# A change to a kernel

A Trainium2 kernel in Tile for eight cores. Each change is traced through the code before it is run; then its result is given, and at the end why.

## The inputs

From the reference program:

~~~python
kernel_name = 'mk_macaron_d1_jaxref_r8_beb9ea'
_drawn_inputs = setup_float32
def setup_float32(seed: int=0):
    np.random.seed(seed)
    _w = jnp.asarray
    def _L0_attn_setup():
        import jax, jax.numpy as jnp
        import numpy as np
        D_MODEL = 128
        N_HEAD = 16
        HEAD_DIM = D_MODEL // N_HEAD
        EPS = 1e-06
        B, T = (4, 128)
        def _eml(x, agg, eps=EPS):
            return jnp.log(jnp.abs(x) + eps) - jnp.log(agg + eps)
        def _split_heads(t):
            b, s, _ = t.shape
            return t.reshape(b, s, N_HEAD, HEAD_DIM).transpose(0, 2, 1, 3)
        key = jax.random.key(0)
        k0, k1, k2, k3 = jax.random.split(key, 4)
        x = jax.random.normal(k0, (B, T, D_MODEL), dtype=jnp.float32)
        bound = 0.1 / np.sqrt(D_MODEL)
        w_qkv = jax.random.uniform(k1, (3 * D_MODEL, D_MODEL), jnp.float32, -bound, bound)
        w_ky = jax.random.uniform(k2, (D_MODEL, D_MODEL), jnp.float32, -bound, bound)
        w_proj = jax.random.uniform(k3, (D_MODEL, D_MODEL), jnp.float32, -bound, bound)
        return {'x': x, 'w_qkv': w_qkv, 'w_ky': w_ky, 'w_proj': w_proj}
    _L0_attn_in = _L0_attn_setup()
    def _L0_ffn_setup():
        import jax, jax.numpy as jnp
        import numpy as np
        S, N, D, F, E = (256, 8, 128, 512, 8)
        STD = 0.02
        key = jax.random.key(0)
        ks = jax.random.split(key, 5)
        x = jax.random.normal(ks[0], (S, N, D), dtype=jnp.float32)
        Wg = jax.random.normal(ks[1], (E, D), dtype=jnp.float32) * STD
        W1 = jax.random.normal(ks[2], (E, F, D), dtype=jnp.float32) * STD
        b1 = jnp.zeros((E, F), dtype=jnp.float32)
        W2 = jax.random.normal(ks[3], (E, D, F), dtype=jnp.float32) * STD
        b2 = jnp.zeros((E, D), dtype=jnp.float32)
        return {'x': x, 'Wg': Wg, 'W1': W1, 'b1': b1, 'W2': W2, 'b2': b2}
    _L0_ffn_in = _L0_ffn_setup()
    _d = {'L0_attn_x': _L0_attn_in['x'], 'L0_attn_w_qkv': _L0_attn_in['w_qkv'], 'L0_attn_w_ky': _L0_attn_in['w_ky'], 'L0_attn_w_proj': _L0_attn_in['w_proj'], 'L0_ffn_Wg': _L0_ffn_in['Wg'], 'L0_ffn_W1': _L0_ffn_in['W1'], 'L0_ffn_b1': _L0_ffn_in['b1'], 'L0_ffn_W2': _L0_ffn_in['W2'], 'L0_ffn_b2': _L0_ffn_in['b2']}
    _x0 = _d['L0_attn_x']
    _d['L0_attn_x'] = jax.random.normal(jax.random.fold_in(jax.random.key(0), 1), (4, 512, 128), dtype=_x0.dtype)
    del _x0
    return _d
def setup_float32(seed=0):
    import zlib
    import numpy as np
    out = dict(_drawn_inputs(seed))
    spreads = {'L0_ffn_b1': (0.0, 0.8), 'L0_ffn_b2': (0.0, 0.457)}
    factors = {'L0_attn_w_qkv': 8.0,
     'L0_attn_w_ky': 8.0,
     'L0_attn_w_proj': 8.0,
     'L0_ffn_Wg': 2.965,
     'L0_ffn_W1': 5.925,
     'L0_ffn_W2': 5.367}
    for name, (base, spread) in spreads.items():
        noise = np.random.default_rng([zlib.crc32(name.encode()), seed]).standard_normal(out[name].shape)
        drawn = base * np.exp(spread * noise) if base else spread * noise
        out[name] = jnp.asarray(drawn.astype(out[name].dtype))
    for name, factor in factors.items():
        out[name] = (out[name] * factor).astype(out[name].dtype)
    return out
def setup_inputs():
    return {k: jnp.asarray(v).astype(jnp.bfloat16) for k, v in setup_float32(0).items()}
~~~

## The kernel

This version passes the check below. Parts that the changes do not touch are left out, as marked.

~~~python
import math
from concourse import mybir, bass
from concourse.libnrt import get_dma_mask_from_physical, logical_to_physical_core_id, PhysicalAddress
AF = mybir.ActivationFunctionType
ALU = mybir.AluOpType
AX = mybir.AxisListType
PSUM = bass.MemoryType.PSUM
BF = mybir.dt.bfloat16
F16 = mybir.dt.float16
F32 = mybir.dt.float32
I32 = mybir.dt.int32
U32 = mybir.dt.uint32
ET = mybir.EngineType
EPS = 1e-6
CM = 96
C1, C2 = 64, 80
def input_shard_spec():
    return {
        "L0_attn_x": (("core_a", "core_b"), "hbm", None),
        "L0_attn_w_ky": ("hbm", None),
# ... lines 21 to 26 left out
def peer(arm, r):
    ph = phys(arm, r)
    pa = PhysicalAddress.from_phys(ph)
    return dict(pid=pa.pnc, routing_id=arm.pa.rid, dma_engine_mask=get_dma_mask_from_physical(arm.pa.phys, ph))
# ... lines 31 to 40 left out
ABS.110 LN.102 PV.100 ABS.111 LN.110 PV.102 NA LN.111 PV.110 PV.111 NB
# ... lines 42 to 45 left out
def kernel(tc, ins, outs):
    nc = tc.nc
    with tc.sbuf_pool(name="cst", bufs=1) as cst, tc.sbuf_pool(name="wk", bufs=2) as wk, \
# ... lines 49 to 51 left out
        body(tc, nc, ins, outs, cst, wk, eb, gbp, pp, pp1)
def body(tc, nc, ins, outs, cst, wk, eb, gbp, pp, pp1):
    x = ins["L0_attn_x"]
    out = outs[0]
    ve, ac, te, gp = nc.vector, nc.scalar, nc.tensor, nc.gpsimd
    def big():
        return pp.tile([128, 2, 512], F32, name="big")
    def bank(n):
        return pp1.tile([128, 512], F32, name=n)
    W1 = cst.tile([128, 8, 512], BF, name="W1")
    W2 = cst.tile([128, 8, 512], BF, name="W2")
    xall = cst.tile([128, 2, 256], BF, name="xall")
    oall = cst.tile([128, 2, 2, 64], BF, name="oall")
    every = cst.tile([128, 8, 256], BF, name="every")
    w1n = cst.tile([128, 4, 128], BF, name="w1n")
    nc.sync.dma_start(out=w1n[:], in_=ins["L0_ffn_W1"][0].rearrange("(f c) d -> f c d", c=4))
    xb = cst.tile([128, 2, 128], BF, name="xb")
    nc.scalar.dma_start(out=xb[:], in_=x[0].rearrange("(p t) d -> p t d", t=2))
    ac.preload_act_table_set("natural_log_exp_and_others")
    wgn = cst.tile([8, 128], BF, name="wgn")
    nc.sync.dma_start(out=wgn[:], in_=ins["L0_ffn_Wg"][:, :])
    w2n = cst.tile([128, 512], BF, name="w2n")
    nc.sync.dma_start(out=w2n[:], in_=ins["L0_ffn_W2"][0])
    b1z = cst.tile([128, 512], BF, name="b1z")
    ysb = cst.tile([128, 8, 128], BF, name="ysb")
    b2z = cst.tile([8, 128], BF, name="b2z")
    wpn = cst.tile([128, 128], BF, name="wpn")
    wqn = cst.tile([64, 4, 128], BF, name="wqn")
    dif = cst.tile([128, 128], F32, name="dif")
    gp.iota(dif[:], pattern=[[1, 128]], base=0, channel_multiplier=-1, allow_small_or_imprecise_dtypes=True)
    ones = cst.tile([128, 256], BF, name="ones")
    ve.memset(ones[:], 1.0)
    ident = cst.tile([128, 128], BF, name="ident")
    ve.tensor_scalar(out=ident[:], in0=dif[:], scalar1=0.0, scalar2=None, op0=ALU.is_equal)
    with tc.collective(replica_groups=[list(range(8))],
                       shared_outs=[W1[:], W2[:], xall[:], oall[:], every[:]], sems=5) as cc:
        body2(tc, nc, ins, out, cst, wk, eb, gbp, pp, pp1, cc, locals())
def body2(tc, nc, ins, out, cst, wk, eb, gbp, pp, pp1, cc, L):
    W1, W2, xall, oall, every = (L[k] for k in ("W1", "W2", "xall", "oall", "every"))
    w1n, xb, wgn, w2n, b1z, b2z, ysb, wpn, wqn, dif, ones, ident = (L[k] for k in (
        "w1n", "xb", "wgn", "w2n", "b1z", "b2z", "ysb", "wpn", "wqn", "dif", "ones", "ident"))
    ve, ac, te, gp = nc.vector, nc.scalar, nc.tensor, nc.gpsimd
    def big():
        return pp.tile([128, 2, 512], F32, name="big")
    def bank(n):
        return pp1.tile([128, 512], F32, name=n)
    ve.memset(b1z[:], 0.0)
    for i in range(2):
        nc.sync.dma_start(out=b1z[32 * i:32 * i + 8, :], in_=ins["L0_ffn_b1"][:, :])
    indf = cst.tile([128, 8], F32, name="indf")
    for i in range(4):
        gp.iota(indf[32 * i:32 * i + 32], pattern=[[1, 8]], base=0, channel_multiplier=-1, allow_small_or_imprecise_dtypes=True)
    iota8 = cst.tile([128, 8], F32, name="iota8")
    gp.iota(iota8[:], pattern=[[1, 8]], base=0, channel_multiplier=0, allow_small_or_imprecise_dtypes=True)
# ... lines 106 to 116 stand in the diff
    ve.tensor_scalar(out=identf[:], in0=dif[:], scalar1=0.0, scalar2=None, op0=ALU.is_equal)
    stri = cst.tile([128, 128], BF, name="stri")
    ve.tensor_scalar(out=stri[:], in0=dif[:], scalar1=0.0, scalar2=None, op0=ALU.is_gt)
    ind = cst.tile([128, 8, C2], BF, name="ind")
    ve.tensor_scalar(out=ind[:], in0=indf[:].unsqueeze(2).to_broadcast([128, 8, C2]), scalar1=0.0, scalar2=None, op0=ALU.is_equal)
    base = {}
    for c in (C1, C2):
        base[c] = cst.tile([128, 2, 8], BF, name="base%d" % c)
        ve.tensor_scalar(out=base[c][:], in0=iota8[:].unsqueeze(1).to_broadcast([128, 2, 8]), scalar1=c / 128.0, scalar2=None, op0=ALU.mult)
    io16 = cst.tile([128, 8 * C2], F16, name="io16")
    id16 = cst.tile([128, 128], F16, name="id16")
    utri = cst.tile([128, 128], BF, name="utri")
    cmf = cst.tile([128, 128], F32, name="cmf")
    cmc = cst.tile([128, 128], I32, name="cmc")
    cmi = cst.tile([128, 512], I32, name="cmi")
    cm2 = cst.tile([128, 384], I32, name="cm2")
    def transposes(v, srcs, idn=ident, w=128):
        for i, s in enumerate(srcs):
            te.transpose(out=v[0:s.shape[1], i * w:i * w + s.shape[0]], in_=s, identity=idn[0:s.shape[0], 0:s.shape[0]])
    def warm(o, n, rhs):
        for _ in range(n):
            te.matmul(o, lhsT=ident[:], rhs=rhs, start=True, stop=True, skip_group_check=True)
    def bigbf():
        return big()[:].rearrange("p a b -> p (a b)").bitcast(BF)
    def ln_stats(src):
        mv = wk.tile([128, 2, 2], F32, name="mv")
        st = wk.tile([128, 2, 6], F32, name="st")
        for t in range(2):
            ve.bn_stats(out=st[:, t, :], in_=src[:, t, :])
        for t in range(2):
            ve.bn_aggr(out=mv[:, t, :], in_=st[:, t, :])
        rs = wk.tile([128, 2], F32, name="rs")
        ac.activation(out=rs[:], in_=mv[:, :, 1], func=AF.Ln, bias=epsc[:])
# ... lines 150 to 161 stand in the diff
            te.matmul(o, lhsT=ident[:], rhs=ones[:, 0:128], start=h is None, stop=True, skip_group_check=True)
    fill(15)
    v, va1 = bigbf(), bigbf()
    transposes(v, [w1n[:, c, :] for c in range(2)])
    transposes(va1, [w1n[:, c, :] for c in range(2, 4)])
    xT0 = cst.tile([128, 256], F32, name="xT0")
    v2 = bigbf()
    transposes(v2, [xb[:, t, :] for t in range(2)])
    w1t = cst.tile([128, 512], BF, name="w1t")
    w2t = cst.tile([128, 512], BF, name="w2t")
    wgt = cst.tile([128, 8], F32, name="wgt")
    wgf = cst.tile([8, 128], F32, name="wgf")
    wgm = cst.tile([8, 1], F32, name="wgm")
    ve.tensor_scalar(out=wgf[:], in0=wgn[:], scalar1=-1.0 / 128, scalar2=0.0, op0=ALU.mult, op1=ALU.add, accum_out=wgm[:])
    ac.activation(out=w1t[:, 0:256], in_=v[:, 0:256], func=AF.Copy)
    ve.tensor_copy(out=w1t[:, 256:512], in_=va1[:, 0:256])
    inc1 = cc.remote_dma_broadcast_einops(W1[:], w1t[:], remote_sem=cc.sems[0], repeat="R p f -> S p R f")
    ve.tensor_scalar(out=wgf[:], in0=wgn[:], scalar1=wgm[:], scalar2=None, op0=ALU.add)
    ac.activation(out=xT0[:], in_=v2[:, 0:256], func=AF.Copy)
    gp.memset(cmi[:], 0x7fffffff)
    gp.memset(cm2[:], 0x7fffffff)
    zer = cst.tile([128, 128], BF, name="zer")
    gp.memset(zer[:], 0.0)
    wpad = cst.tile([128, 3, 8, 32], BF, name="wpad")
    va = cst.tile([128, 4, 8, 9], BF, name="va")
    fill(6)
    wgp = bank("a")
    te.transpose(out=wgp[:, 0:8], in_=wgf[:], identity=identf[0:8, 0:8])
    fill(4)
    st0 = wk.tile([128, 2, 6], F32, name="st")
    ve.bn_stats(out=st0[:, 0, :], in_=xb[:, 0, :])
    ve.tensor_copy(out=wgt[:], in_=wgp[:, 0:8])
    ve.bn_stats(out=st0[:, 1, :], in_=xb[:, 1, :])
    mv0 = wk.tile([128, 2, 2], F32, name="mv")
    for t in range(2):
        ve.bn_aggr(out=mv0[:, t, :], in_=st0[:, t, :])
    ve.tensor_scalar(out=utri[:], in0=dif[:], scalar1=0.0, scalar2=None, op0=ALU.is_ge)
    ve.tensor_scalar(out=id16[:], in0=dif[:], scalar1=0.0, scalar2=None, op0=ALU.is_equal)
    ve.tensor_scalar(out=cmf[:], in0=utri[:], scalar1=-1.0, scalar2=None, op0=ALU.mult)
    ve.tensor_copy(out=io16[:], in_=iof[:])
    wgs = cst.tile([128, 2, 8], BF, name="wgs")
    ve.tensor_copy(out=wgs[:, 0, :], in_=wgt[:])
    ve.tensor_copy(out=cmc[:], in_=cmf[:])
    rs0 = wk.tile([128, 2], F32, name="rs")
    ac.activation(out=rs0[:], in_=mv0[:, :, 1], func=AF.Ln, bias=epsc[:])
    ac.activation(out=rs0[:], in_=rs0[:], func=AF.Exp, scale=-0.5)
    stats1 = (mv0, rs0)
    if True:
        def w2_transposes():
            v = bigbf()
            transposes(v, [w2n[:].rearrange("d (f c) -> d c f", c=4)[:, c, :] for c in range(4)])
            ac.activation(out=w2t[:], in_=v[:, 0:512], func=AF.Copy)
        def w2_broadcast():
            return cc.remote_dma_broadcast_einops(W2[:], w2t[:], remote_sem=cc.sems[1], repeat="R p f -> S p R f")
        def bias1(h, j, C):
            for c in range(4):
                for i in range(2):
                    r = slice(32 * i, 32 * i + 32)
                    te.matmul(h[:, i, c * C:(c + 1) * C], lhsT=b1z[r, :].rearrange("p (f c) -> p c f", c=4)[:, c, :], rhs=ind[r, 2 * j + i, 0:C],
                              start=(c == 0), stop=False, skip_group_check=True)
        def pre_bias(C):
            hs = [big(), big()]
            for j in range(2):
                bias1(hs[j], j, C)
            return hs
        def logits(xTt, C):
            lg, rk = bank("a"), bank("b")
            for t in range(2):
                te.matmul(lg[:, t * 8:t * 8 + 8], lhsT=xTt(t), rhs=wgt[:], start=(t == 0), stop=True, skip_group_check=True)
            te.matmul(rk[:, 0:16], lhsT=ones[:, 0:128], rhs=base[C][:].rearrange("p a b -> p (a b)"), start=True, stop=False, skip_group_check=True)
            return lg, rk
        def moe(src, xTt, dst, first, stats, hs, lr=None, make_src=None):
            C = C1 if first else C2
            NS = 8 * C
            H = NS // 2
            incw2 = None
            if first:
                lr = logits(xTt, C)
                w2_transposes()
            lg, rk = lr
            lz = lg
            if not first:
                lz = wk.tile([128, 16], F32, name="lz")
                ac.activation(out=lz[:], in_=lg[:, 0:16], func=AF.Copy)
            mx = wk.tile([128, 2, 8], F32, name="mx")
            ix = wk.tile([128, 2, 8], U32, name="ix")
            oh = wk.tile([128, 2, 8], BF, name="oh")
            xn = wk.tile([128, 2, 128], BF, name="xn")
            def norm(t, eng):
                eng.tensor_scalar(out=xn[:, t, :], in0=src[:, t, :], scalar1=mv[:, t, 0:1], scalar2=rs[:, t:t + 1], op0=ALU.subtract, op1=ALU.mult)
            if first:
                mv, rs = stats
                hs = [big()]
# ... lines 255 to 261 stand in the diff
                ve.max_index(out=ix[:, t, :], in_max=mx[:, t, :], in_values=lg[:, t * 8:t * 8 + 8])
            ve.tensor_tensor(out=oh[:], in0=iota8[:].unsqueeze(1).to_broadcast([128, 2, 8]), in1=ix[:, :, 0:1].to_broadcast([128, 2, 8]), op=ALU.is_equal)
            z = wk.tile([128, 2, 8], F32, name="zl")
            sl = wk.tile([128, 2], F32, name="sl")
            jk = wk.tile([128, 2, 8], F32, name="jk")
# ... lines 267 to 272 stand in the diff
                ac.preload_act_table_set("gelu_and_others")
            def slots():
                for t in range(2):
                    ve.scalar_tensor_tensor(out=jk[:, t, :], in0=rk[:, t * 8:t * 8 + 8], scalar=1.0, in1=oh[:, t, :], op0=ALU.mult, op1=ALU.mult, accum_out=sl[:, t:t + 1])
            def place(i):
                for t in range(2):
                    ve.tensor_scalar(out=P[:, t, i * H:(i + 1) * H], in0=io16[:, i * H:(i + 1) * H], scalar1=sl[:, t:t + 1], scalar2=None, op0=ALU.is_equal)
# ... lines 280 to 285 stand in the diff
                make_src()
            te.matmul(rk[:, 0:8], lhsT=stri[:], rhs=oh[:, 0, :], start=False, stop=False, skip_group_check=True)
            te.matmul(rk[:, 8:16], lhsT=ones[:, 0:128], rhs=oh[:, 0, :], start=False, stop=False, skip_group_check=True)
            te.matmul(rk[:, 8:16], lhsT=stri[:], rhs=oh[:, 1, :], start=False, stop=False, skip_group_check=True)
            for t in range(2):
                te.matmul(rk[:, 16:24], lhsT=ones[:, 0:128], rhs=oh[:, t, :], start=False, stop=True, skip_group_check=True)
            if first:
                hs.append(big())
# ... lines 294 to 310 stand in the diff
                mv = wk.tile([128, 2, 2], F32, name="mv")
                st = wk.tile([128, 2, 6], F32, name="st")
                for t in range(2):
                    ve.bn_stats(out=st[:, t, :], in_=src[:, t, :])
# ... lines 315 to 325 stand in the diff
                ve.scalar_tensor_tensor(out=nb[:], in0=mv[:, 1, 0:1], scalar=-1.0, in1=rs[:, 1:2], op0=ALU.mult, op1=ALU.mult)
                ac.activation(out=xn[:, 1, :], in_=src[:, 1, :], func=AF.Identity, bias=nb[:], scale=rs[:, 1:2])
                norm(0, ve)
                zops(gp)
            place(1)
            xdp = [bank("b"), big()]
            X = lambda i: xdp[0] if i == 0 else xdp[1][:, 0, :]
            for i in range(2):
                for t in range(2):
                    te.matmul(X(i)[:, 0:H], lhsT=xn[:, t, :], rhs=P[:, t, i * H:(i + 1) * H], start=(t == 0), stop=(t == 1))
            xd = wk.tile([128, 2, H], BF, name="xd")
            for i in range(2):
                for q in range(2):
                    o, w = xd[:, i, q * 2 * C:(q + 1) * 2 * C], X(i)[:, q * 2 * C:(q + 1) * 2 * C]
                    if i == 0 or not first:
                        ve.tensor_copy(out=o, in_=w)
                    else:
# ... lines 343 to 350 stand in the diff
                cc.wait_inc(cc.sems[1], incw2, acquire=[W2[:]])
            gs = []
            def mat1(j):
                if j >= 2:
                    hs.append(big())
                    bias1(hs[j], j, C)
                for i in range(2):
                    e = 2 * j + i
                    for c in range(4):
                        te.matmul(hs[j][:, i, c * C:(c + 1) * C], lhsT=W1[:, e, c * 128:(c + 1) * 128], rhs=xdf[:, e * C:(e + 1) * C],
                                  start=False, stop=(c == 3), skip_group_check=True)
                g = gbp.tile([128, 2, 4 * C], BF, name="g")
                if j == 3:
                    for i in range(2):
                        ac.activation(out=g[:, i, :], in_=hs[j][:, i, 0:4 * C], func=AF.Gelu)
                else:
                    ac.activation(out=g[:], in_=hs[j][:, :, 0:4 * C], func=AF.Gelu)
                gs.append(g)
            def mat2(j, i, o, own=False):
# ... lines 370 to 389 stand in the diff
            ve.reciprocal(out=pr[:], in_=pr[:])
            mat1(1)
            mat1(2)
            mat1(3)
            rv = nc.values_load(ci[0:1, 0:1], engines=(ET.PE, ET.Activation, ET.DVE), min_val=0, max_val=256)
            def copy(on_ve, o, i):
                if on_ve:
# ... lines 397 to 416 stand in the diff
                ohf = wk.tile([128, 2, 8], F32, name="ohf")
                ve.tensor_copy(out=ohf[:], in_=oh[:])
                vo = bigbf()
                transposes(vo, [oh[:, t, :] for t in range(2)])
                ohT = wk.tile([8, 256], BF, name="ohT")
                ve.tensor_copy(out=ohT[:], in_=vo[0:8, 0:256])
                vx = bigbf()
                xm = wk.tile([128, 2, 8, 128], BF, name="xm")
                for t in range(2):
                    for e in range(8):
                        ve.tensor_scalar(out=xm[:, t, e, :], in0=xn[:, t, :], scalar1=ohf[:, t, e:e + 1], scalar2=None, op0=ALU.mult)
                transposes(vx, [xm[:, t, e, :] for e in range(8) for t in range(2)])
                xmT = wk.tile([128, 8, 256], BF, name="xmT")
                ve.tensor_copy(out=xmT[:].rearrange("p a b -> p (a b)"), in_=vx[:, 0:2048])
                h = big()
                for c in range(4):
                    o = h[:, c // 2, (c % 2) * 256:(c % 2) * 256 + 256]
                    te.matmul(o, lhsT=b1z[0:8, :].rearrange("p (f c) -> p c f", c=4)[:, c, :], rhs=ohT[:], start=(c % 2 == 0), stop=False, skip_group_check=True)
                    for e in range(8):
# ... lines 436 to 442 stand in the diff
                    te.matmul(bs[:, t * 128:(t + 1) * 128], lhsT=ohT[:, t * 128:(t + 1) * 128], rhs=b2z[:], start=(t == 0), stop=True, skip_group_check=True)
                ve.tensor_copy(out=acc[:].rearrange("p a b -> p (a b)"), in_=bs[:, 0:256])
                for t in range(2):
                    y = big()
                    for c in range(4):
                        for k in range(2):
                            te.matmul(y[:, k, :], lhsT=g[:, c, t * 128:(t + 1) * 128], rhs=W2[:, 4 * k:4 * k + 4, c * 128:(c + 1) * 128],
                                      start=(c == 0), stop=(c == 3))
                    for e in range(8):
                        ve.scalar_tensor_tensor(out=acc[:, t, :], in0=y[:, e // 4, (e % 4) * 128:(e % 4) * 128 + 128], scalar=ohf[:, t, e:e + 1],
                                                in1=acc[:, t, :], op0=ALU.mult, op1=ALU.add)
                    ve.scalar_tensor_tensor(out=dst[:, t, :], in0=acc[:, t, :], scalar=pr[:, t:t + 1], in1=src[:, t, :], op0=ALU.mult, op1=ALU.add)
        x1 = cst.tile([128, 2, 128], F32, name="x1")
        moe(xb, lambda t: xT0[:, t * 128:(t + 1) * 128], x1, True, stats1, None)
        v = bigbf()
        transposes(v, [wqn[:, i, :] for i in range(4)])
        wv = cst.tile([128, 64], BF, name="wv")
        for i, j in ((0, 0), (3, 2), (1, 1)):
            ac.activation(out=wpad[:, j, :, 0:8], in_=v[:, i * 128:i * 128 + 64].rearrange("p (h j) -> p h j", j=8), func=AF.Copy)
        v2 = bigbf()
        transposes(v2, [wpn[:]])
        wpt = cst.tile([128, 128], BF, name="wpt")
        mv = wk.tile([128, 2, 2], F32, name="mv")
        st = wk.tile([128, 2, 6], F32, name="st")
        rs = wk.tile([128, 2], F32, name="rs")
        xn = wk.tile([128, 2, 128], BF, name="xn")
        xnT = cst.tile([128, 256], BF, name="xnT")
        xnTr = xnT[:].rearrange("d (p t) -> d t p", t=2)
        for t in range(2):
            ve.bn_stats(out=st[:, t, :], in_=x1[:, t, :])
            ve.bn_aggr(out=mv[:, t, :], in_=st[:, t, :])
            ac.activation(out=rs[:, t:t + 1], in_=mv[:, t, 1:2], func=AF.Ln, bias=epsc[:])
            ac.activation(out=rs[:, t:t + 1], in_=rs[:, t:t + 1], func=AF.Exp, scale=-0.5)
        for t in range(2):
            ve.tensor_scalar(out=xn[:, t, :], in0=x1[:, t, :], scalar1=mv[:, t, 0:1], scalar2=rs[:, t:t + 1], op0=ALU.subtract, op1=ALU.mult)
        fill(16)
        v0, v1 = bank("a")[:].bitcast(BF), bigbf()
        transposes(v0, [xn[:, 0, :]])
        ac.activation(out=xnTr[:, 0, :], in_=v0[:, 0:128], func=AF.Copy)
        transposes(v1, [xn[:, 1, :]])
        ve.tensor_copy(out=xnTr[:, 1, :], in_=v1[:, 0:128])
# ... lines 484 to 488 left out
        ac.activation(out=wv[:], in_=v[:, 256:320], func=AF.Copy)
        ac.activation(out=wpt[:], in_=v2[:, 0:128], func=AF.Copy)
        v = big()
        x1T = cst.tile([128, 256], F32, name="x1T")
        for t in range(2):
            te.transpose(out=v[:, 0, t * 128:(t + 1) * 128], in_=x1[:, t, :], identity=identf[:])
        ac.activation(out=x1T[:], in_=v[:, 0, 0:256], func=AF.Copy)
        ve.tensor_tensor(out=wgs[:, 1, :], in0=wgt[:], in1=wgs[:, 0, :], op=ALU.subtract)
        for o in (cmi[:, 0:128], cm2[:, 0:128], cm2[:, 256:384]):
            ve.tensor_tensor(out=o, in0=o, in1=cmc[:], op=ALU.bitwise_and)
        wpp = bank("b")
        wps = cst.tile([128, 2, 8], BF, name="wps")
        for i in range(2):
            te.matmul(wpp[:, 0:8], lhsT=wpn[:], rhs=wgs[:, i, :], start=(i == 0), stop=(i == 1))
        ve.tensor_copy(out=wps[:, 0, :], in_=wpp[:, 0:8])
        ve.tensor_tensor(out=wps[:, 1, :], in0=wpp[:, 0:8], in1=wps[:, 0, :], op=ALU.subtract)
        xa = xall[:].rearrange("p a b -> p (a b)")
        scale = 1.0 / math.sqrt(8.0)
# ... lines 507 to 509 left out
        def proj(o, j, s):
            te.matmul(o, lhsT=wpad[:, j, 4 * s:4 * s + 4, :].rearrange("p a b -> p (a b)"), rhs=xa, start=True, stop=True)
# ... lines 512 to 514 left out
        e15 = math.exp(15.0)
# ... lines 516 to 524 left out
        def scores(c, lhs, rhs):
            s, pr, kk = c
            p = big()
            for kt, col, n in KT[kk]:
                for m in range(2):
                    hh = 2 * pr + m
                    te.matmul(p[:, m, col:col + n], lhsT=lhs[32 * hh:32 * hh + 32, s, kt * 128:(kt + 1) * 128],
                              rhs=rhs[32 * hh:32 * hh + 32, s, kt * 128:512], start=(col == 0), stop=True, skip_group_check=True)
            return p
        def diag(t, kk):
            if kk < 2:
                gp.affine_select(out=t[:, :, 0:128], in_=t[:, :, 0:128], compare_op=ALU.is_ge, fill=0.0, base=0,
                                 pattern=[[0, 2], [1, 128]], channel_multiplier=-1)
            else:
                dv = t[:].rearrange("p m (b c) -> p m b c", b=2)[:, :, :, 0:128]
                gp.affine_select(out=dv, in_=dv, compare_op=ALU.is_ge, fill=0.0, base=0,
                                 pattern=[[0, 2], [0, 2], [1, 128]], channel_multiplier=-1)
# ... lines 542 to 549 left out
        def t_EX(c):
            n = WD[c[2]]
            R['e', c] = e = eb.tile([128, 2, 512], BF, name="e")
            ac.activation(out=e[:, :, 0:n], in_=R['ly', c][:, :, 0:n], func=AF.Exp)
        def t_CLIP(c):
            n = WD[c[2]]
            e = R['e', c]
            eng = gp if key(c) in CLIP_POOL else ve
# ... lines 558 to 560 left out
        def t_AGG(c):
            s, pr, kk = c
            for m, kt, qt, col in blocks(c):
                o = 288 + s * 16 + qt * 4 + 2 * pr + m
                te.matmul(R['av'][:, o:o + 1], lhsT=R['e', c][:, m, col:col + 128], rhs=ones[:, 0:1], start=False, stop=(kk == 2), skip_group_check=True)
        def recips(s, h):
            ag = R['av'][:, 288 + 16 * s:304 + 16 * s].rearrange("p (a b) -> p a b", a=4)[:, :, h]
            ve.tensor_scalar(out=c1[:, s, :, h], in0=ag, scalar1=3 * EPS, scalar2=None, op0=ALU.add)
            ve.tensor_scalar(out=c0[:, :, s, h], in0=ag, scalar1=2 * EPS, scalar2=None, op0=ALU.add)
            ve.reciprocal(out=c1[:, s, :, h], in_=c1[:, s, :, h])
        def spread(eng, s, qt, h, n):
            eng.tensor_copy(out=cbx[:, s, qt, h], in_=c1[:, s, qt, h].unsqueeze(3).to_broadcast([128, 4, n, 32]))
# ... lines 573 to 579 left out
        def t_CX1():
            spread(gp, 1, slice(0, 4), slice(0, 4), 4)
        def spread_t(s, h, rows):
            R['ct', s] = ct = bank("a")
            for qt in range(4):
                te.matmul(ct[rows, qt * 128:(qt + 1) * 128], lhsT=cbx[:, s, qt, h, :].rearrange("p a b -> p (a b)"),
                          rhs=ident[:], start=(qt == 0), stop=True, skip_group_check=True)
# ... lines 587 to 591 left out
        def t_CB(g):
            s, pr = g
            h = slice(64 * pr, 64 * pr + 64)
            ve.tensor_tensor(out=qc[h, s, :], in0=qT[h, s, :], in1=R['ct', s][h, :], op=ALU.mult)
        def t_CB1():
            ve.tensor_tensor(out=qc[:, 1, :], in0=qT[:, 1, :], in1=R['ct', 1][:, :], op=ALU.mult)
        def t_Z(c):
            R['zp', c] = scores(c, kT, qc)
        def t_ABS(c):
# ... lines 601 to 604 left out
            if key(c) in ABS_ACT:
                ac.activation(out=z[:, :, 0:n], in_=zp[:, :, 0:n], func=AF.Abs)
            else:
                msk = (cmi[:, 0:n] if kk < 2 else cm2[:]).unsqueeze(1).to_broadcast([128, 2, n])
# ... lines 609 to 611 left out
        def t_LN(c):
            n = WD[c[2]]
            R['w', c] = w = gbp.tile([128, 2, 512], BF, name="w")
            ac.activation(out=w[:, :, 0:n], in_=R['z', c][:, :, 0:n], func=AF.Ln, bias=1.0)
        def t_PV(c):
            s, pr, kk = c
            for m, kt, qt, col in blocks(c):
                h = 4 * s + 2 * pr + m
                first = False
                if h < 6:
                    o = R['av'][:, qt * 72 + h * 9:qt * 72 + h * 9 + 9]
                else:
                    if 'av2' not in R:
                        R['av2'] = bank("a")
                        first = True
                    o = R['av2'][:, qt * 18 + m * 9:qt * 18 + m * 9 + 9]
                te.matmul(o, lhsT=R['w', c][:, m, col:col + 128], rhs=va[:, kt, h, :], start=first, stop=(kk == 2), skip_group_check=True)
        def evac(n, o, i):
            if n in EVAC_ACT:
                ac.activation(out=o, in_=i, func=AF.Copy)
            else:
                ve.tensor_copy(out=o, in_=i)
        def t_PQ0():
            R['pq0'] = bank("a")
            proj(R['pq0'][:], 0, 0)
        def t_PY0():
            R['py0'] = bank("b")
            proj(R['py0'][:], 2, 0)
        def t_Q0():
            ac.activation(out=qT[:, 0, :], in_=R['pq0'][:], func=AF.Copy, scale=scale)
# ... lines 642 to 645 left out
        def t_PQ1():
            R['pq1'] = big()
            proj(R['pq1'][:, 0, :], 0, 1)
        def t_PY1():
            R['py1'] = big()
            proj(R['py1'][:, 0, :], 2, 1)
        def t_Q1():
            if 'Q1' in EVAC_ACT:
                ac.activation(out=qT[:, 1, :], in_=R['pq1'][:, 0, :], func=AF.Copy, scale=scale)
            else:
                ve.tensor_scalar(out=qT[:, 1, :], in0=R['pq1'][:, 0, :], scalar1=scale, scalar2=None, op0=ALU.mult)
        def t_KY1():
            evac('KY1', kyT[:, 1, :], R['py1'][:, 0, :])
        def t_PK(s):
            R['pk', s] = big()
# ... lines 661 to 663 left out
        def t_V():
            R['av'] = bank("b")
            te.matmul(R['av'][:, 0:320], lhsT=zer[:], rhs=xa[:, 0:320], start=True, stop=False, skip_group_check=True)
            R['pv'] = p = bank("a")
            for t in range(4):
                te.matmul(p[:, t * 64:(t + 1) * 64], lhsT=xa[:, t * 128:(t + 1) * 128], rhs=wv[:], start=(t == 0), stop=True, skip_group_check=True)
        def t_VA():
            ve.tensor_copy(out=va[:, :, :, 0:8].rearrange("p a b c -> p (a b) c"), in_=R['pv'][:, 0:256].rearrange("p (a c) -> p a c", c=8))
        def t_CUM():
            R['pc'] = pc = bank("a")
            for qt in range(4):
                for kt in range(qt + 1):
                    te.matmul(pc[:, qt * 72:(qt + 1) * 72], lhsT=utri[:] if kt == qt else ones[:, 0:128], rhs=va[:, kt].rearrange("p a b -> p (a b)"),
                              start=(qt == 0 and kt == 0), stop=(kt == qt), skip_group_check=True)
        def t_CUMV():
            evac('CUMV', cum[:].rearrange("p a b c -> p (a b c)"), R['pc'][:, 0:288])
        def t_DR():
            ve.reciprocal(out=c0[:].rearrange("p a b c -> p (a b c)"), in_=c0[:].rearrange("p a b c -> p (a b c)"))
        def t_DL():
            ac.activation(out=dl[:], in_=c0[:].rearrange("p a b c -> p (a b c)"), func=AF.Ln, scale=EPS, bias=1.0)
        def t_ND():
            gp.tensor_tensor(out=nd[:].rearrange("p a b c -> p (a b) c"), in0=cum[:].rearrange("p a b c -> p (a b) c"),
                             in1=dl[:].unsqueeze(2).to_broadcast([128, 32, 9]), op=ALU.mult)
            gp.tensor_scalar(out=nd[:, :, :, 8], in0=nd[:, :, :, 8], scalar1=EPS, scalar2=None, op0=ALU.add)
        osb = cst.tile([128, 4, 8, 8], BF, name="osb")
        rd = cst.tile([128, 4, 8], F32, name="rd")
        def finish(h, n, av):
            ve.tensor_tensor(out=nd[:, :, h, :], in0=nd[:, :, h, :], in1=av, op=ALU.add)
            ve.reciprocal(out=rd[:, :, h], in_=nd[:, :, h, 8])
            ve.tensor_tensor(out=osb[:, :, h, :], in0=nd[:, :, h, 0:8], in1=rd[:, :, h].unsqueeze(3).to_broadcast([128, 4, n, 8]), op=ALU.mult)
        def t_NA():
            finish(slice(0, 6), 6, R['av'][:, 0:288].rearrange("p (a b c) -> p a b c", a=4, b=8)[:, :, 0:6, :])
        def t_NB():
            finish(slice(6, 8), 2, R['av2'][:, 0:72].rearrange("p (a b c) -> p a b c", a=4, b=2))
        fns = {k[2:]: f for k, f in locals().items() if k.startswith('t_')}
        lastpv = [i for i, n in enumerate(ORDER) if n[:2] == 'PV'][-4:]
        fb = None
        for i, n in enumerate(ORDER):
            f, _, a = n.partition('.')
            a = tuple(int(d) for d in a)
            fns[f](*((a[0],) if len(a) == 1 else (a,) if a else ()))
            if i in lastpv:
                fb = fb or big()
                for _ in range(4):
                    te.matmul(fb[:, 0, 0:128], lhsT=ident[:], rhs=ones[:, 0:128], start=True, stop=True, skip_group_check=True)
        for arm in tc.SwitchCoreId([ET.Pool], n=512):
            r = arm.logical % 8
            for d in (r ^ 1, r):
                for i in range(2):
# ... lines 713 to 718 stand in the diff
        transposes(v, [oall[:, t].rearrange("p a b -> p (a b)") for t in range(2)])
        oT = wk.tile([128, 256], BF, name="oT")
        ve.tensor_copy(out=oT[:], in_=v[:, 0:256])
        oTr = oT[:].rearrange("d (p t) -> d t p", t=2)
        for t in range(2):
            for i in range(2):
                te.matmul(lr[0][:, t * 8:t * 8 + 8], lhsT=oTr[:, t, :], rhs=wps[:, i, :], start=False, stop=True, skip_group_check=True)
        p = big()
        for t in range(2):
            te.matmul(p[:, 1, t * 128:(t + 1) * 128], lhsT=oTr[:, t, :], rhs=wpt[:], start=(t == 0), stop=True, skip_group_check=True)
        x2 = cst.tile([128, 2, 128], F32, name="x2")
        def make_x2():
            ve.tensor_tensor(out=x2[:], in0=x1[:], in1=p[:, 1, 0:256].rearrange("p (t d) -> p t d", t=2), op=ALU.add)
        x3 = cst.tile([128, 2, 128], BF, name="x3")
        moe(x2, None, x3, False, None, hs, lr, make_x2)
        inc5 = cc.remote_dma_broadcast_einops(every[:], x3[:].rearrange("p a b -> p (a b)"), remote_sem=cc.sems[4], repeat="R p f -> S p R f")
        cc.wait_inc(cc.sems[4], inc5, acquire=[every[:]])
    nc.sync.dma_start(out=out[:, :, :].rearrange("b s d -> (b s) d").rearrange("(r p t) d -> p r (t d)", r=8, t=2), in_=every[:])
~~~

## The check

Each version is built for the chip and then run in the instruction-level simulator with its race detector on. The run must end, and the outputs must be finite and agree with the reference within bounds. A version can fail by a data race, a semaphore race, a deadlock, NaN or inf, wrong values, a read of memory that it has not written, or a refusal by the build. The simulator fills memory that was never written with NaN and refuses most reads of bytes that still belong to an earlier tile. Tile gives a tile its slot at its first write; tiles of one tag take their slots in the order in which the code first writes them, while other ready work may be reordered; a deadlock over slots is found when the kernel is built.

## Change 1, to the kernel above

~~~diff
--- before.py
+++ after.py
@@ -106,11 +106,17 @@
     iof = cst.tile([128, 8 * C2], F32, name="iof")
     gp.iota(iof[:], pattern=[[1, 8 * C2]], base=0, channel_multiplier=0, allow_small_or_imprecise_dtypes=True)
     pidx = {}
-    for c in (C1, C2):
+    pidx[C1] = cst.tile([128, 4], F32, name="pidx64")
+    gp.iota(pidx[C1][:], pattern=[[2 * C1, 4]], base=0, channel_multiplier=1, allow_small_or_imprecise_dtypes=True)
+    for c in (C2,):
         pidx[c] = cst.tile([128, 8], F32, name="pidx%d" % c)
         gp.memset(pidx[c][:], -1.0)
         gp.iota(pidx[c][0:c], pattern=[[c, 8]], base=0, channel_multiplier=1, allow_small_or_imprecise_dtypes=True)
         gp.iota(pidx[c][CM:CM + 1], pattern=[[c, 8]], base=C2, channel_multiplier=0, allow_small_or_imprecise_dtypes=True)
+    etile = cst.tile([128, 16], F32, name="etile")
+    mhalf = cst.tile([128, 2], F32, name="mhalf")
+    gp.memset(etile[:], math.e)
+    gp.memset(mhalf[:], -0.5)
     epsc = cst.tile([128, 1], F32, name="epsc")
     ve.memset(epsc[:], 1e-5)
     identf = cst.tile([128, 128], F32, name="identf")
@@ -150,12 +156,6 @@
         ac.activation(out=rs[:], in_=rs[:], func=AF.Exp, scale=-0.5)
         return mv, rs
     nc.sync.dma_start(out=wpn[:], in_=ins["L0_attn_w_proj"][:, :])
-    nc.sync.dma_start(out=wqn[:, 3, :], in_=ins["L0_attn_w_ky"][:, :])
-    nc.sync.dma_start(out=b2z[:], in_=ins["L0_ffn_b2"][:, :])
-    pid = nc.sync.partition_id()
-    half = pid % 2
-    nc.sync.dma_start(out=wqn[:, 0:3, :],
-                      in_=ins["L0_attn_w_qkv"][:, :].rearrange("(b h r) d -> r b h d", b=3, h=2)[:, :, bass.ds(half, 1), :].squeeze(2))
     def fill(n, h=None):
         o = bank("b")[:, 0:128] if h is None else h[:, 0, 384:512]
         for _ in range(n):
@@ -255,7 +255,7 @@
                 bias1(hs[0], 0, C)
                 fill(6, hs[0])
             else:
-                fill(4, hs[0])
+                fill(7, hs[0])
             for t in range(2):
                 ve.max(out=mx[:, t, :], in_=lg[:, t * 8:t * 8 + 8])
             for t in range(2):
@@ -267,6 +267,12 @@
             P = wk.tile([128, 2, NS], BF, name="P")
             se = wk.tile([128, 2], F32, name="se")
             def zops(eng):
+                if not first:
+                    for t in range(2):
+                        gp.tensor_scalar(out=z[:, t, :], in0=lz[:, t * 8:t * 8 + 8], scalar1=mx[:, t, 0:1], scalar2=rs[:, t:t + 1], op0=ALU.subtract, op1=ALU.mult)
+                    zf = z[:].rearrange("p a b -> p (a b)")
+                    gp.tensor_tensor(out=zf, in0=etile[:], in1=zf, op=ALU.pow)
+                    return
                 for t in range(2):
                     eng.tensor_scalar(out=z[:, t, :], in0=lz[:, t * 8:t * 8 + 8], scalar1=mx[:, t, 0:1], scalar2=rs[:, t:t + 1], op0=ALU.subtract, op1=ALU.mult)
                 ac.activation(out=z[:], in_=z[:], func=AF.Exp)
@@ -280,6 +286,17 @@
             if first:
                 norm(0, gp)
                 incw2 = w2_broadcast()
+                gp.memset(wqn[0:1, 3, 0:2], 0.0)
+                gp.memset(b2z[0:1, 0:2], 0.0)
+                gp.memset(ysb[64:CM].rearrange("p a b -> p (a b)"), 0.0)
+                gp.memset(wqn[0:1, 0:3, 0:2], 0.0)
+                nc.sync.dma_start(out=wqn[:, 3, :], in_=ins["L0_attn_w_ky"][:, :])
+                nc.sync.dma_start(out=b2z[:], in_=ins["L0_ffn_b2"][:, :])
+                pid = nc.sync.partition_id()
+                half = pid % 2
+                nc.sync.dma_start(out=wqn[:, 0:3, :],
+                                  in_=ins["L0_attn_w_qkv"][:, :].rearrange("(b h r) d -> r b h d", b=3, h=2)[:, :, bass.ds(half, 1), :].squeeze(2))
+                nc.sync.dma_start(out=ysb[CM:CM + 1], in_=ins["L0_ffn_b2"][:, :].unsqueeze(0))
                 zops(ve)
                 norm(1, ve)
             else:
@@ -294,17 +311,20 @@
                 bias1(hs[1], 1, C)
                 fill(7, hs[0])
             else:
-                fill(8, hs[0])
+                fill(11, hs[0])
             slots()
             cm = wk.tile([128, 1], F32, name="cm")
             ve.tensor_reduce(out=cm[:], in_=rk[:, 16:24], axis=AX.X, op=ALU.max)
-            slb = wk.tile([128, 2, CM + 1], F16, name="slb")
-            gp.tensor_scalar(out=slb[:, :, CM], in0=ix[:, :, 0], scalar1=float(C), scalar2=float(C2), op0=ALU.mult, op1=ALU.add)
-            gp.tensor_copy(out=slb[:, :, 0:CM], in_=sl[:].unsqueeze(2).to_broadcast([128, 2, CM]))
+            NR = 2 * C if first else CM + 1
+            NB = 2 * C if first else CM
+            slb = wk.tile([128, 2, NR], F16, name="slb%d" % C)
+            if not first:
+                gp.tensor_scalar(out=slb[:, :, CM], in0=ix[:, :, 0], scalar1=float(C), scalar2=float(C2), op0=ALU.mult, op1=ALU.add)
+            gp.tensor_copy(out=slb[:, :, 0:NB], in_=sl[:].unsqueeze(2).to_broadcast([128, 2, NB]))
             s16 = wk.tile([128, 256], F16, name="s16")
             def slot_rows(bc):
                 for t in range(2):
-                    te.matmul(bc[0:CM + 1, t * 128:(t + 1) * 128], lhsT=slb[:, t, :], rhs=id16[:], start=(t == 0), stop=True, skip_group_check=True)
+                    te.matmul(bc[0:NR, t * 128:(t + 1) * 128], lhsT=slb[:, t, :], rhs=id16[:], start=(t == 0), stop=True, skip_group_check=True)
             if first:
                 place(0)
             else:
@@ -315,11 +335,11 @@
                 for t in range(2):
                     ve.bn_aggr(out=mv[:, t, :], in_=st[:, t, :])
                 rs = wk.tile([128, 2], F32, name="rs")
-                ac.activation(out=rs[:], in_=mv[:, :, 1], func=AF.Ln, bias=epsc[:])
-                ac.activation(out=rs[:], in_=rs[:], func=AF.Exp, scale=-0.5)
+                gp.tensor_scalar(out=rs[:], in0=mv[:, :, 1], scalar1=1e-5, scalar2=None, op0=ALU.add)
+                gp.tensor_tensor(out=rs[:], in0=rs[:], in1=mhalf[:], op=ALU.pow)
                 bc = bank("b")
                 slot_rows(bc)
-                fill(4, hs[0])
+                fill(9, hs[0])
                 ac.activation(out=s16[0:CM + 1, :], in_=bc[0:CM + 1, 0:256], func=AF.Copy)
                 place(0)
                 nb = wk.tile([128, 1], F32, name="nb")
@@ -343,8 +363,6 @@
                         ac.activation(out=o, in_=w, func=AF.Copy)
             xdf = xd[:].rearrange("p a b -> p (a b)")
             if first:
-                gp.memset(ysb[64:CM].rearrange("p a b -> p (a b)"), 0.0)
-                nc.sync.dma_start(out=ysb[CM:CM + 1], in_=ins["L0_ffn_b2"][:, :].unsqueeze(0))
                 gp.memset(wpad[:].rearrange("p a b c -> p (a b c)"), 0.0)
                 gp.memset(va[:].rearrange("p a b c -> p (a b c)"), 1.0)
                 cc.wait_inc(cc.sems[0], inc1, acquire=[W1[:]])
@@ -370,20 +388,30 @@
                 for c in range(4):
                     te.matmul(o, lhsT=gs[j][:, i, c * C:(c + 1) * C], rhs=W2[:, 2 * j + i, c * 128:(c + 1) * 128], start=(c == 0 and (own or i == 0)), stop=(c == 3),
                               skip_group_check=True)
-            def comb(cb, e):
-                for t in range(2):
-                    te.matmul(cb[:, t * 128:(t + 1) * 128], lhsT=PT[0:CM + 1, e, t * 128:(t + 1) * 128], rhs=ysb[0:CM + 1, e, :],
-                              start=(e == 0 and t == 0), stop=(e == 7), skip_group_check=True)
+            def mat2_pair(j, o):
+                for c in range(4):
+                    for i in range(2):
+                        te.matmul(o[C * i:C * i + C, 0:128], lhsT=gs[j][:, i, c * C:(c + 1) * C], rhs=W2[:, 2 * j + i, c * 128:(c + 1) * 128],
+                                  start=(c == 0 and i == 0), stop=(c == 3), skip_group_check=True)
+            def comb(cb, e, y):
+                for t in range(2):
+                    te.matmul(cb[:, t * 128:(t + 1) * 128], lhsT=PT[0:NR, e, t * 128:(t + 1) * 128], rhs=y[0:NR, e, :],
+                              start=(e == 0 and t == 0), stop=(e == NG - 1 and not first), skip_group_check=True)
             mat1(0)
             if first:
                 bc = bank("a")
                 slot_rows(bc)
-                ve.tensor_copy(out=s16[0:CM + 1, :], in_=bc[0:CM + 1, 0:256])
+                ve.tensor_copy(out=s16[:], in_=bc[:, 0:256])
+                vo = bank("b")[:].bitcast(BF)
+                transposes(vo, [oh[:, t, :] for t in range(2)])
+                ohT = wk.tile([8, 256], BF, name="ohT1")
+                ac.activation(out=ohT[:], in_=vo[0:8, 0:256], func=AF.Copy)
             ci = wk.tile([128, 1], I32, name="ci")
             ve.tensor_copy(out=ci[:], in_=cm[:])
-            PT = wk.tile([128, 8, 256], BF, name="PT")
-            for e in range(8):
-                ve.tensor_scalar(out=PT[0:CM + 1, e, :], in0=s16[0:CM + 1, :], scalar1=pidx[C][0:CM + 1, e:e + 1], scalar2=None, op0=ALU.is_equal)
+            NG = 4 if first else 8
+            PT = wk.tile([128, NG, 256], BF, name="PT%d" % NG)
+            for e in range(NG):
+                ve.tensor_scalar(out=PT[0:NR, e, :], in0=s16[0:NR, :], scalar1=pidx[C][0:NR, e:e + 1], scalar2=None, op0=ALU.is_equal)
             pr = wk.tile([128, 2], F32, name="pr")
             ve.tensor_reduce(out=se[:], in_=z[:], axis=AX.X, op=ALU.add)
             ve.tensor_scalar(out=pr[:], in0=se[:], scalar1=2.0, scalar2=None, op0=ALU.mult)
@@ -397,20 +425,31 @@
                     ve.tensor_copy(out=o, in_=i)
                 else:
                     ac.activation(out=o, in_=i, func=AF.Copy)
-            ys = [bank("a"), bank("b"), big()[:, 0, :]]
-            for j in range(3):
+            if first:
+                y64 = cst.tile([128, 4, 128], BF, name="y64")
+                for j in range(4):
+                    o = bank("ab"[j]) if j < 2 else big()[:, 0, :]
+                    mat2_pair(j, o)
+                    copy(j % 2 == 1, y64[:, j, :], o[:, 0:128])
+                ac.preload_act_table_set("natural_log_exp_and_others")
+                yc = bank("b")
+                for e in range(4):
+                    comb(yc, e, y64)
+                for t in range(2):
+                    te.matmul(yc[:, t * 128:(t + 1) * 128], lhsT=ohT[:, t * 128:(t + 1) * 128], rhs=b2z[:], start=False, stop=True, skip_group_check=True)
+            else:
+                ys = [bank("a"), bank("b"), big()[:, 0, :]]
+                for j in range(3):
+                    for i in range(2):
+                        mat2(j, i, ys[j][0:C, i * 128:(i + 1) * 128])
+                    copy(j % 2 == 1, ysb[0:C, 2 * j:2 * j + 2, :].rearrange("p a b -> p (a b)"), ys[j][0:C, 0:256])
+                y3 = [big()[:, 0, :], bank("a")]
                 for i in range(2):
-                    mat2(j, i, ys[j][0:C, i * 128:(i + 1) * 128])
-                copy(j % 2 == 1, ysb[0:C, 2 * j:2 * j + 2, :].rearrange("p a b -> p (a b)"), ys[j][0:C, 0:256])
-            y3 = [big()[:, 0, :], bank("a")]
-            for i in range(2):
-                mat2(3, i, y3[i][0:C, 0:128], True)
-                copy(i == 0, ysb[0:C, 6 + i, :], y3[i][0:C, 0:128])
-            if first:
-                ac.preload_act_table_set("natural_log_exp_and_others")
-            yc = bank("b")
-            for e in range(8):
-                comb(yc, e)
+                    mat2(3, i, y3[i][0:C, 0:128], True)
+                    copy(i == 0, ysb[0:C, 6 + i, :], y3[i][0:C, 0:128])
+                yc = bank("b")
+                for e in range(8):
+                    comb(yc, e, ysb)
             for t in range(2):
                 ve.scalar_tensor_tensor(out=dst[:, t, :], in0=yc[:, t * 128:(t + 1) * 128], scalar=pr[:, t:t + 1], in1=src[:, t, :], op0=ALU.mult, op1=ALU.add)
             with tc.If(rv > C, preferred_fallthrough_block=False):
@@ -436,7 +475,8 @@
                         te.matmul(o, lhsT=W1[:, e, c * 128:(c + 1) * 128], rhs=xmT[:, e, :], start=False, stop=(e == 7), skip_group_check=True)
                 g = gbp.tile([128, 4, 256], BF, name="gd", bufs=1)
                 ac.activation(out=g[:].rearrange("p a b -> p (a b)"), in_=h[:].rearrange("p a b -> p (a b)"), func=AF.Gelu)
-                ac.preload_act_table_set("natural_log_exp_and_others")
+                if first:
+                    ac.preload_act_table_set("natural_log_exp_and_others")
                 bs = bank("a")
                 acc = wk.tile([128, 2, 128], F32, name="acc")
                 for t in range(2):
@@ -713,6 +753,7 @@
                     cc.remote_dma(oall[:, i, r & 1, :], osb[:, 2 * (d & 1) + i].rearrange("p a b -> p (a b)"),
                                   remote_sem=cc.sems[3], **peer(arm, d))
             cc.wait_inc(cc.sems[3], 2 * incs(arm, (r, r ^ 1)), acquire=[oall[:]])
+        ac.preload_act_table_set("gelu_and_others")
         hs = pre_bias(C2)
         lr = logits(lambda t: x1T[:, t * 128:(t + 1) * 128], C2)
         v = bigbf()
~~~

### Trace

1. The diff, in order.
 - `pidx[C1]` becomes [128,4] with value 128e+p; `pidx[C2]` is unchanged. New SBUF constants are `etile` [128,16] and `mhalf` [128,2].
 - The loads of `wqn` and `b2z` move into `moe(first)`, behind small Pool memsets. The `ysb` memset and its row-96 load move there too.
 - `fill` counts grow: 4 to 7, 8 to 11, 4 to 9.
 - `zops` in the second moe uses Pool `pow`; `rs` there uses Pool add and `pow`.
 - `slb` takes tags slb64/slb80 and width `NR` (128 or 97).
 - `comb` takes a source `y`; `mat2_pair` is new and writes partitions 0-63 and 64-127 of one bank.
 - First moe: `s16` is full, `ohT1` is new, `PT4` replaces the eight-group PT, `y64` is new, and b2 comes through a matmul with `ohT`.
 - The fallback preloads the log table only when `first`; a gelu preload stands before `pre_bias(C2)`.

2. Do the slot indices of the first moe still match? With C=64 the slot number is 64·expert+rank, up to 511, exact in F16. Group e=0 has `pidx` 0..127, which is experts 0 and 1; e=3 has 384..511, which is experts 6 and 7. `mat2_pair(j)` puts expert 2j on rows 0-63 and 2j+1 on rows 64-127 of `y64[:, j]`. Row p of group j is therefore slot 128j+p, the same numbering. `slb[:, t, :]` has 128 columns, so `bc[0:128]` is written whole and `s16[:]` reads only written rows. The indices agree.

3. Is every moved load made before its readers? `b2z` is first read by the new `te.matmul(yc..., rhs=b2z[:])`, after the DMA in the same moe. `wqn` is read by `transposes(v, [wqn[:, i, :] ...])` after the first moe. The memsets of `wqn[0:1, ...]`, `b2z[0:1, 0:2]` and `ysb[64:CM]` precede their DMAs in code, and the dependencies are tracked by tile access. For `ysb`, the Pool memset covers rows 64-95 and the DMA row 96; the second moe copies into rows 0-79. Rows 80-95 stay zero, and `PT[0:97]` meets only written rows. This closes.

4. Are the Pool operations legal, with operands in SBUF? `lz` is a wk copy in the second moe, and `mx`, `rs`, `mv`, `z`, `etile` and `mhalf` are all SBUF. The value is e^((l-max)·rs), equal to the removed Exp, and (var+1e-5)^-0.5 equals Ln followed by Exp(-0.5). The base of each `pow` is positive, so no NaN arises. `zops(gp)` comes after `rs` is assigned in the non-first branch. The Trainium skill does not say how Pool evaluates `pow`; nothing printed shows a refusal.

5. Do the larger fills disturb `hs[0]`? They write columns 384:512 of half 0. With C=80 the bias and mat1 columns end at 320. The columns are disjoint, and `start` is False for a given h. No harm results.

6. Does the slot order of PSUM tags still go round? In the first moe tag "a" is written as `lg`, `bc`, then `o` for j=0, and in the fallback `bs`. Tag "b" runs `rk`, `xdp[0]`, `vo`, `o` for j=1, then `yc`. `rk` is last read by `slots()` and the `cm` reduction, before `xdp`; `vo` is read once by the ScalarE copy into `ohT`, and `o` for j=1 is copied to `y64` before `yc` starts. The j=2 and j=3 outputs use `big`, once Gelu has consumed earlier `hs`. No later tile's first write is needed by an earlier tile's reader in the printed order. No cycle appears.

7. Are the accumulate flags of `mat2_pair` right? The line is `start=(c == 0 and i == 0)`, with `o[C * i:C * i + C, 0:128]`. Trip c=0,i=0 writes rows 0-63 with start. Trip c=0,i=1 writes rows 64-127 without start. Trip c=1,i=0 and the last trip c=3,i=1 both accumulate. The Trainium skill's PSUM page says that a first matmul clears the written-bits of its 2 KiB bank only over the 32-partition quadrants it writes. M=64 from partition 0 covers quadrants 0 and 1. Quadrants 2 and 3 keep their bits when c=0,i=1 arrives.
   In the removed scheme both `i` of j=0 to 2 wrote rows 0..C-1 at different columns of one bank, so one start covered both; `mat2` still does so. The new layout moves i=1 to other quadrants, so the same flag pattern no longer covers it.

8. Are the bits in quadrants 2 and 3 set at that moment? For j=0, `o = bank("a")`; pp1 gives each tag its own slot, if its buffer count is one (that line is left out). The earlier tile there is `bc`, written by `slot_rows` with 128 output rows, `start=(t == 0)`, columns 0:256. That sets bits on all four quadrants of columns 0:127 and leaves slot numbers there. `lhsT=slb[:, t, :]` against `id16` leaves in every row the token's `sl` value, 0..511 or so. The c=0,i=1 trip therefore adds expert 1's product onto those slot numbers.
   For j=1, `bank("b")` last had a 128-row write by `xdp[0]` (columns 0:256); the `vo` transposes write 8 rows, so they can affect only quadrant 0. Rows 64-127 keep the dispatched activations with bits set.
   For j=2 and j=3, the `big` banks held earlier 128-row outputs such as `hs` or X(1), again with bits set where those were written. Even with more pp1 buffers, nothing in the printed lines clears quadrants 2 and 3 for this group.

9. What follows? `copy` carries the sums into `y64[:, j, :]`, rows 64-127 wrong. `comb` selects those rows for every token of an odd expert: `PT[0:128, e, ...]` has its one in rows 64-127. For expert 1 the error is of the order of tens to hundreds, against outputs of order one. `pr` scales it into `x1`. The old data are finite: slot numbers, activations, preactivations. So the deviation is finite rather than NaN. The fallback `tc.If(rv > C)` rewrites `dst` only when an expert has more than 64 tokens on that core, and most cores need not take it.

10. Remaining places. `yc` starts at e=0,t=0 on all 128 rows, and the bias matmul with K=8 adds to the same columns; its operands `ohT` and `b2z` both start at partition 0. The gelu preload stands before the second moe, whose printed ScalarE functions are Copy, Identity and Gelu. Both halves of a pair are TensorE writes in different column tiles, whose sharing of a bank the PSUM page permits.

11. Weighing. Indices, loads, Pool operands and slot order close. The missing start for the upper half of each pair is met on every schedule: odd experts' rows add to what the bank held before. The simulator could report the accumulation onto an earlier tile's bytes as a stale read instead, but the expected first symptom is finite, wrong output. The forecast is wrong values.

Verdict before the run: it gives wrong values (chance of passing: 14 in 100).

### Result

The version read memory that it had not written, or went out of bounds.

~~~text
concourse.bass_interp.WorkerFailure: Worker process crashed during simulation: 3 (exit code 1), 5 (exit code 1), 6 (exit code 1), 7 (exit code 1)
Worker 3 raised RuntimeError: Attempt to read data for psum tensor a_455 (id: 19) accessed memory that's potentially conflicting with
- a_373 (line 97, id: 15)
~~~

## Trying a fix

Steps 7 and 8 found it. `a_455` is likely `mat2_pair`'s `o` for j=0 and `a_373`, made by `bank` at line 97, likely `bc`. The refused read is the accumulation onto rows 64-127. Each half needs its own first-matmul clear.

~~~diff
--- before.py
+++ after.py
@@ -393,5 +393,5 @@
                     for i in range(2):
                         te.matmul(o[C * i:C * i + C, 0:128], lhsT=gs[j][:, i, c * C:(c + 1) * C], rhs=W2[:, 2 * j + i, c * 128:(c + 1) * 128],
-                                  start=(c == 0 and i == 0), stop=(c == 3), skip_group_check=True)
+                                  start=(c == 0), stop=(c == 3), skip_group_check=True)
             def comb(cb, e, y):
                 for t in range(2):
~~~

With C=64 the halves fill quadrants 0-1 and 2-3, so the clear at c=0, i=1 leaves the first half's bits alone, and c=1 to 3 add to their own half. All four pairs share the line. No tile or space is added. The remaining risk is a fault in the second moe, such as Pool `pow` or the shared ysb, that the early crash hid; the trace gives no sign of one. Chance of passing: 82 in 100.

The patched version passed the check.

The pass confirms that a start for the upper half of each pair clears the refused read, and that the Pool `pow` lines and the `ysb` handling raise no failure in this check. The patched version was not run on a chip. It cures the fault, adds no order between instructions and gives up no part of the change. No other printed place needs the same mending.

## Why change 1 failed

The PSUM page of the Trainium skill gives the deciding rule: a starting matmul clears written-bits only in its own bank, over the 32-partition quadrants it writes. Before the change, `mat2` put both experts of a shared bank on the same rows at different columns, so one start served both. `mat2_pair` moves the second expert of a pair to rows 64-127, where no start of its group clears the bits. On a chip, the same rule adds slot numbers to expert 1's product with no error.

The trace in hindsight. Steps 7 and 8 reached the cause. The error is in step 11: "The simulator could report the accumulation onto an earlier tile's bytes as a stale read instead, but the expected first symptom is finite, wrong output."

That ranked the symptom without applying the stated check, which refuses a read of bytes that still belong to an earlier tile. An accumulating matmul reads its destination, so the refusal comes before any output exists to compare. Step 9's numbers describe what a chip would produce, by the rule, not what the simulator meets first.

Steps 2 and 5 hold: the slot numbering 128j+p, and the fill columns 384:512 against an end at 320. The patched version keeps both as they were.

To carry over. When a matmul group is moved to other partitions of a bank, check that every 32-partition quadrant the group writes is covered by a starting matmul before the first product lands there. One start serves all the quadrants it writes. If the bank's last tile left bits set at the written columns, a missing start is a read of that tile, which this checker refuses before values are compared.
